# A change to a kernel

A Trainium2 kernel in raw Bass. Each change is traced through the code before it is run; then its result is given, and at the end why.

## The inputs

The reference program's inputs, by name, type and shape:

~~~text
x: float32 [3125, 256]
src: int32 [103125]
dst: int32 [103125]
edge_attr_8: float32 [103125, 8]
edge_weight: float32 [103125]
L0_gnn_Wq: float32 [256, 256]
L0_gnn_Wk: float32 [256, 256]
L0_gnn_Wv: float32 [256, 256]
L0_gnn_Wo: float32 [256, 256]
L0_ffn_router_w1: float32 [256, 128]
L0_ffn_router_b1: float32 [128]
L0_ffn_router_w2: float32 [128, 6]
L0_ffn_router_b2: float32 [6]
L0_ffn_expert_w1: float32 [6, 256, 256]
L0_ffn_expert_b1: float32 [6, 256]
L0_ffn_expert_w2: float32 [6, 256, 256]
L0_ffn_expert_b2: float32 [6, 256]
L0_ffn_expert_w3: float32 [6, 256, 256]
L0_ffn_expert_b3: float32 [6, 256]
L1_gnn_weight: float32 [256, 256]
L1_gnn_attn_l: float32 [4, 64]
L1_gnn_attn_r: float32 [4, 64]
L1_ffn_Wr: float32 [256, 8]
L1_ffn_br: float32 [8]
L1_ffn_W1: float32 [8, 256, 256]
L1_ffn_b1: float32 [8, 256]
L1_ffn_g1: float32 [8, 256]
L1_ffn_be1: float32 [8, 256]
L1_ffn_m1: float32 [8, 256]
L1_ffn_v1: float32 [8, 256]
L1_ffn_W2: float32 [8, 256, 256]
L1_ffn_b2: float32 [8, 256]
L1_ffn_g2: float32 [8, 256]
L1_ffn_be2: float32 [8, 256]
L1_ffn_m2: float32 [8, 256]
L1_ffn_v2: float32 [8, 256]
L1_ffn_Wo: float32 [8, 256, 256]
L1_ffn_bo: float32 [8, 256]
L2_gnn_W: float32 [2, 128, 256]
L2_gnn_b: float32 [2, 128]
L2_gnn_a: float32 [2, 256]
L2_ffn_weight: float32 [256, 256]
L2_ffn_bias: float32 [256]
L3_gnn_W: float32 [256, 256]
L3_gnn_b: float32 [256]
L3_ffn_gamma: float32 [256]
L3_ffn_beta: float32 [256]
L3_ffn_Wr: float32 [256, 8]
L3_ffn_br: float32 [8]
L3_ffn_W1: float32 [8, 256, 512]
L3_ffn_b1: float32 [8, 512]
L3_ffn_W2: float32 [8, 512, 256]
L3_ffn_b2: float32 [8, 256]
~~~

## The kernel

This version passes the check below. Parts that the changes do not touch are left out, as marked.

~~~python
import concourse.bass as bass
from concourse import mybir
from contextlib import ExitStack
fp32 = mybir.dt.float32
i32 = mybir.dt.int32
bf16 = mybir.dt.bfloat16
ALU = mybir.AluOpType
ACT = mybir.ActivationFunctionType
AX = mybir.AxisListType
P = 128
N = 3125
F = 256
E = 103125
TILES = -(-N // P)
NP = TILES * P
GROUP = 5
# ... lines 17 to 22 left out
    def sb(self, name, shape, dt=fp32):
        return self.ctx.enter_context(self.nc.sbuf_tensor(f"{self.name}_{name}", shape, dt))
    def ps(self, name, shape, dt=fp32):
        return self.ctx.enter_context(self.nc.psum_tensor(f"{self.name}_{name}", shape, dt))
    def sem(self, name):
        self.sems.append(self.nc.alloc_semaphore(f"{self.name}_{name}"))
        return self.sems[-1]
# ... lines 30 to 32 left out
def rows(dram, g, n):
    return dram[bass.ds(g * n, n), :].rearrange("(t p) d -> p t d", p=P)
# ... lines 35 to 37 left out
    return bass.IndirectOffsetOnAxis(ap=ap, axis=0)
# ... lines 39 to 41 left out
    row = rows_to.shape[2] if rows_to is not None else sum(o.shape[1] for o in out_drams)
# ... lines 43 to 46 left out
        ident = s.sb("ident", [P, P])
        w = s.sb("w", [P, 2, row])
        bias = s.sb("bias", [P, row]) if bias_dram is not None else None
# ... lines 50 to 59 left out
        prod = s.sb("prod", [P, F]) if dots else None
        og = [s.sb(f"og{v}", [P, GROUP, row]) for v in range(2)] if rows_to is None else None
        tp = s.ps("tp", [P, 3 * 512])
        po = [s.ps(f"po{i}", [P, 1024]) for i in range(2)]
# ... lines 64 to 70 left out
        const_loaded = s.sem("const_loaded")
# ... lines 72 to 81 left out
        tile_out = s.sem("tile_out")
        stored = [s.sem(f"stored{v}") for v in range(2)]
# ... lines 84 to 281 left out
MIX = 4
def moe_phase(nc, name, ident_dram, left, right, x_dram, mixed_dram, out_dram, router, gate, w1, hidden_act, w2, w3, b3,
              beside, inner_norm=None):
    Ex, _, H = w1.shape
    MB = H // P
    deep = w2 is not None
    KC = 2 if deep else MB
    halves = [(0, 3), (3, GROUP)]
# ... lines 290 to 292 left out
        ident = s.sb("ident", [P, P])
# ... lines 294 to 316 left out
        score = s.sb("score", [P, TILES, MIX])
# ... lines 318 to 331 left out
        acc = s.sb("acc", [P, GROUP, F])
        before = s.sb("before", [P, Ex, Ex])
# ... lines 334 to 340 left out
        total = s.sb("total", [P, TILES])
        if gate != "softmax":
            sel = s.sb("sel", [P, TILES, Ex])
            over = s.sb("over", [P, TILES, Ex, Ex])
# ... lines 345 to 349 left out
        const_loaded = s.sem("const_loaded")
# ... lines 351 to 380 left out
        stored = s.sem("stored")
# ... lines 382 to 708 left out
PAIR = 2 * P
REGION = NP + PAIR
SLABS = 3
ROW = F + 4
TARGET_ROW, CHOICE, AHEAD, SHARE = F, F + 1, F + 2, F + 3
def sparse_moe_phase(nc, name, ident_dram, before_dram, x_dram, out_dram, sorted_dram, router, gate, w1, act_1, b1,
                     w2, b2, w3, b3, inner_norm=None, slab=None, clear=None):
    Ex, _, H = w1.shape
    MB = H // P
# ... lines 718 to 720 left out
    BLOCKS = TILES + Ex
# ... lines 722 to 727 left out
    with ExitStack() as ctx:
        s = Scope(nc, ctx, name)
        ident = s.sb("ident", [P, P])
# ... lines 731 to 766 left out
        prior = s.sb("prior", [P, Ex, Ex])
# ... lines 768 to 771 left out
        over_all = s.sb("over", [P, GROUP, Ex, Ex])
# ... lines 773 to 786 left out
        ends = s.sb("ends", [P, Ex])
        shift = s.sb("shift", [P, Ex])
        count = s.sb("count", [P, BLOCKS + 1], i32)
# ... lines 790 to 796 left out
        rows_of = s.sb("rows_of", [P, Ex], i32)
        total = s.sb("total", [P, 1], i32)
# ... lines 799 to 820 left out
        const_loaded = s.sem("const_loaded")
# ... lines 822 to 885 left out
        def blocks_of(eng, run, loaded=None):
# ... lines 887 to 903 left out
        with nc.Block() as block:
# ... lines 905 to 982 left out
                def wait_apart(sem, value):
                    pool.wait_ge(sem, value)
                    pool.sem_inc(pool_waited, 1)
# ... lines 986 to 1004 left out
            def _(act):
# ... lines 1006 to 1011 left out
                for step in range(PARTS + 1):
# ... lines 1013 to 1019 left out
                    if step < PARTS:
# ... lines 1021 to 1026 left out
                        if routed:
                            for i, (t0, t1) in enumerate(halves(step)):
                                act.wait_ge(router_hidden, HALVES[step] + i + 1)
                                act.activation(rh[:, t0 * P:t1 * P], pA[i][:, 0:(t1 - t0) * P], ACT.Relu,
                                               bias=rb1[:, 0:1]).then_inc(router_act, 1)
# ... lines 1032 to 1036 left out
                def run(e, b):
                    for j in range(HID):
                        act.wait_ge(hidden_product, b * HID + (j + 1))
                        if j < MB:
                            to, bias = h1[:, j, :], ha[:, e, j:j + 1]
                        else:
                            to, bias = h2[:, j - MB, :], hb[:, e, j - MB:j - MB + 1]
# ... lines 1044 to 1046 left out
            def _(pe):
# ... lines 1048 to 1124 left out
                def turn():
# ... lines 1126 to 1159 left out
            def _(dve):
                def norm(g):
# ... lines 1162 to 1164 left out
                    for i in range(norms):
                        of = x if i == 0 else xn
# ... lines 1167 to 1188 left out
                def choose(g):
                    mine, n = of_part(g), size(g)
                    wide, pairs = [P, n, Ex], [P, n, Ex, Ex]
                    z, z2, ex, top, both = (v[:, 0:n] for v in (z_all, z2_all, ex_all, top_all, both_all))
                    over, same, numbered = (v[:, 0:n] for v in (over_all, same_all, numbered_all))
# ... lines 1194 to 1403 left out
R = 8
SETS = 4
LAG = 2
SLOTS = 64
MAIN = SLOTS // R
ALL_TILES = TILES + 3
N_EXTRA, EXTRA_BASE = 0, 1
NODE, START, DEGREE, TARGET = 0, 1, 2, 3
EDGE_ROWS = -(-E // P)
BUCKETS = P
HEADS = 8
HD = F // HEADS
MSG = HEADS * (HD + 1)
STATE = MSG + HEADS
EDGE = 1 + HEADS
BIG = 1e30
SCALE = float(HD) ** 0.5
ALL_BODIES = TILES * MAIN + 2 * SETS + SETS
def find_edges(nc, s, perm, edges_dram, edges):
# ... lines 1423 to 1433 left out
    def compute(dve, g):
# ... lines 1435 to 1445 left out
        bias = edges[:].bitcast(fp32)[:, mine, :, 1:EDGE]
# ... lines 1447 to 1450 left out
def front_phase(nc, name, a, ends_dram, keys_dram, order_dram, perm, counts, natural, place, main_bodies, edges, kv_dram,
                q_dram):
    with ExitStack() as ctx:
        s = Scope(nc, ctx, name)
        before = s.sb("before", [P, P])
# ... lines 1456 to 1459 left out
        ends = s.sb("ends", [P, EDGE_ROWS], i32)
# ... lines 1461 to 1465 left out
        row = s.sb("row", [P, TILES], i32)
# ... lines 1467 to 1476 left out
        keys = run[:].bitcast(i32).rearrange("p b k -> p (b k)").rearrange("p (k b) -> p k b", b=P)
        mine = s.sb("mine", [P, BUCKETS])
        total = s.sb("total", [P, BUCKETS])
# ... lines 1480 to 1489 left out
        ident = s.sb("ident", [P, P])
        w = s.sb("w", [P, 2, 3 * F])
        rows_in = [s.sb(f"rows_in{v}", [P, GROUP, F]) for v in range(2)]
        stats = s.sb("stats", [P, GROUP, 6])
        mv = s.sb("mv", [P, GROUP, 2])
        std = s.sb("std", [P, GROUP])
        rstd = s.sb("rstd", [P, GROUP])
# ... lines 1497 to 1503 stand in the diff
        po = [s.ps(f"po{v}", [P, 1024]) for v in range(2)]
        ends_loaded = s.sem("ends_loaded")
        before_loaded = s.sem("before_loaded")
        pool_set = s.sem("pool_set")
# ... lines 1508 to 1519 left out
        const_loaded = s.sem("const_loaded")
# ... lines 1521 to 1527 left out
        tile_out = s.sem("tile_out")
        stored = [s.sem(f"stored{v}") for v in range(2)]
# ... lines 1530 to 1532 left out
        with nc.Block() as block:
            @block.sync
            def _(sp):
                sp.dma_start(ends[:], across(ends_dram, EDGE_ROWS)).then_inc(ends_loaded, 16)
                def load(g):
                    sp.dma_start(rows_in[g % 2][:], rows(a["x"], g, GROUP * P)).then_inc(rows_loaded[g], 16)
                load(0)
                sp.dma_start(ident[:], a["ident"]).then_inc(const_loaded, 16)
                for at, m in enumerate((a["L0_gnn_Wk"], a["L0_gnn_Wv"], a["L0_gnn_Wq"])):
                    sp.dma_start(w[:, :, at * F:(at + 1) * F], m.rearrange("(k p) n -> p k n", p=P)).then_inc(const_loaded, 16)
# ... lines 1543 to 1550 left out
            def _(pool):
                pool.iota(node[:], [[P, ALL_TILES]], base=0, channel_multiplier=1)
                pool.iota(apart[:], [[-1, P]], base=0, channel_multiplier=1, allow_small_or_imprecise_dtypes=True)
                pool.iota(iota_bucket[:], [[1, BUCKETS]], base=0, channel_multiplier=0, allow_small_or_imprecise_dtypes=True)
# ... lines 1555 to 1560 stand in the diff
                pool.drain()
                pool.memset(again[:, :, 0:1], 0.0)
                pool.drain().then_inc(pool_set, 1)
                for k in range(TILES):
                    if k % GROUP == 0:
                        pool.wait_ge(row_ready, k // GROUP + 1)
                    pool.indirect_dma_start(out=keys[:, k, :], out_offset=None, in_=keys_dram,
                                            in_offset=rows_at(row[:, k:k + 1])).then_inc(keys_loaded[k // GROUP], 16)
# ... lines 1569 to 1574 left out
                pool.partition_all_reduce(most[:], degf[:], P, bass.bass_isa.ReduceOp.max).then_inc(most_ready, 1)
# ... lines 1576 to 1578 left out
            def _(act):
                def deviate(g):
                    act.wait_ge(var_ready, g + 1)
                    act.activation(std[:], mv[:, :, 1], ACT.Sqrt, bias=epsb[:, 0:1]).then_inc(std_ready, 1)
                def copy_turned(g):
# ... lines 1584 to 1586 left out
                    act.activation(xT[g % 2][:].rearrange("p t k n -> p (t k n)"), tp[:, 0:2 * GROUP * P],
                                   ACT.Copy).then_inc(xT_ready, 1)
                def take(g, t):
                    at = g * GROUP + t
# ... lines 1591 to 1597 stand in the diff
                deviate(1)
                for g in range(GROUPS):
                    take(g, 0)
                    take(g, 1)
# ... lines 1602 to 1606 left out
                        deviate(2)
                    if g == 2:
                        deviate(4)
# ... lines 1610 to 1617 stand in the diff
            def _(pe):
                def turn(g):
                    pe.wait_ge(xn_ready, g + 1)
                    if g >= 1:
                        pe.wait_ge(xT_ready, g)
                    for t in range(GROUP):
                        for k in range(2):
                            c = (t * 2 + k) * P
                            last = nc.tensor.transpose(tp[:, c:c + P], xn[g % 2][:, t, k * P:(k + 1) * P], ident[:])
                    last.then_inc(turned, 1)
                def product(g, t):
                    at = g * GROUP + t
                    if at >= 2:
                        pe.wait_ge(tile_out, at - 1)
# ... lines 1632 to 1647 left out
                pe.wait_ge(const_loaded, 64)
# ... lines 1649 to 1663 left out
            def _(dve):
# ... lines 1665 to 1672 left out
                def scale(g):
# ... lines 1674 to 1743 left out
                for g in range(GROUPS):
                    of = run[:, :, tiles_of(g)]
# ... lines 1746 to 1775 left out
                dve.tensor_scalar(main_bodies[:], bodies[:, 0:TILES], float(MAIN), None, ALU.min)
                dve.tensor_scalar(table[:, :, N_EXTRA], bodies[0:1, :], float(MAIN), 0.0, ALU.subtract, ALU.max)
# ... lines 1778 to 1787 left out
                scale(4)
                for g in range(GROUPS):
                    mark_unused(dve, g)
# ... lines 1791 to 1809 stand in the diff
        past = all_got[:].rearrange("p s r f -> p (s r f)")[:, 0:ALL_BODIES * TILES]\
# ... lines 1811 to 1867 stand in the diff
                def wait_apart(sem, value):
                    pool.wait_ge(sem, value)
                    pool.sem_inc(pool_waited, 1)
                wait_apart(plan_ready, 1)
# ... lines 1872 to 1942 stand in the diff
                    dve.tensor_scalar(groups[:], groups[:], SETS.bit_length() - 1, None, ALU.logical_shift_right)
                    dve.tensor_reduce(tile[:], past[:], AX.X, ALU.add)
                    dve.drain()
                    dve.tensor_tensor(past[:], past[:], over(main_bodies[:], every, "p (a t) -> p a t", a=1), ALU.mult)
                    dve.drain()
                    dve.tensor_reduce(turn[:], past[:], AX.X, ALU.add)
# ... lines 1949 to 2013 stand in the diff
        edge = s.sb("edge", [P, 1], i32)
# ... lines 2015 to 2022 stand in the diff
        record_ready = s.sem("record_ready")
        own_loaded = s.sem("own_loaded")
        state_loaded = s.sem("state_loaded")
# ... lines 2026 to 2031 left out
        stored = s.sem("stored")
        pool_waited = s.sem("pool_waited")
        def slots(eng, body):
            total = eng.value_load(counts[0:1, (ALL_TILES - 1) * 2 + EXTRA_BASE:(ALL_TILES - 1) * 2 + EXTRA_BASE + 1],
                                   min_val=0, max_val=E)
            with eng.If(total > 0):
                with eng.Fori(0, TILES) as t:
# ... lines 2039 to 2042 left out
        with nc.Block() as block:
            @block.gpsimd
            def _(pool):
                def tile(t, n, base):
                    pool.wait_ge(record_ready, t + 1)
                    pool.sem_inc(pool_waited, 1)
                    pool.indirect_dma_start(out=own[:], out_offset=None, in_=q_dram,
                                            in_offset=rows_at(record[:, NODE:NODE + 1])).then_inc(own_loaded, 16)
                    pool.dma_start(state[:], state_dram[bass.ds(t * P, P), :]).then_inc(state_loaded, 16)
                    with pool.Fori(0, n * R) as i:
                        at = base * R + i + 1
                        pool.wait_ge(edge_ready, at)
                        pool.sem_inc(pool_waited, 1)
# ... lines 2056 to 2058 left out
                        pool.sem_inc(pool_waited, 1)
# ... lines 2060 to 2062 left out
                    pool.sem_inc(pool_waited, 1)
                    pool.dma_start(state_dram[bass.ds(t * P, P), :], state[:]).then_inc(stored, 16)
                    pool.wait_ge(stored, t * 16 + 16)
                slots(pool, tile)
            @block.scalar
            def _(act):
                def tile(t, n, base):
                    with act.Fori(0, n * R) as i:
                        at = base * R + i + 1
                        act.wait_ge(shifted, at)
                        act.activation(weight[:].rearrange("p a h -> p (a h)"), score[:].rearrange("p a h -> p (a h)"),
                                       ACT.Exp).then_inc(weight_ready, 1)
                slots(act, tile)
            @block.vector
            def _(dve):
                sums = state[:, 0:MSG].rearrange("p (h d) -> p h d", h=HEADS)
                peak = state[:, MSG:STATE]
                def over(ap, n):
                    return ap.rearrange("p (h a) -> p h a", a=1).to_broadcast([P, HEADS, n])
                def tile(t, n, base):
                    dve.tensor_copy(record[:].rearrange("p (a c) -> p a c", a=1), perm[:, bass.ds(t, 1), :])
# ... lines 2084 to 2090 left out
                    dve.tensor_scalar(edgef[:], edgef[:], float(SLOTS), None, ALU.add)
                    dve.drain()
                    with dve.Fori(0, n * R) as i:
                        at = base * R + i + 1
                        dve.tensor_scalar(edge[:], edgef[:], float(E), None, ALU.min)
                        dve.drain().then_inc(edge_ready, 1)
                        dve.tensor_tensor(taken[:], edgef[:], endf[:], ALU.is_lt)
                        dve.drain()
# ... lines 2099 to 2107 stand in the diff
                        dve.tensor_scalar(score[:, 0, :], score[:, 0, :], taken[:, 0:1], pen[:, 0:1], ALU.mult, ALU.add)
                        dve.drain()
                        dve.tensor_tensor(top[:], score[:, 0, :], peak, ALU.max)
                        dve.drain()
                        dve.tensor_tensor(score[:, 0, :], score[:, 0, :], top[:], ALU.subtract)
                        dve.tensor_tensor(score[:, 1, :], peak, top[:], ALU.subtract)
                        dve.drain().then_inc(shifted, 1)
                        dve.tensor_copy(peak, top[:])
# ... lines 2116 to 2127 stand in the diff
def own_rows(nc, s, loaded, state_dram, place, natural):
    raw = s.sb("raw", [P, TILES, STATE])
    degree = s.sb("degree", [P, TILES])
    inv = s.sb("inv", [P, GROUP, HEADS])
    def gather(pool):
        for k in range(TILES):
            pool.indirect_dma_start(out=raw[:, k, :], out_offset=None, in_=state_dram[0:NP, :],
                                    in_offset=rows_at(place[:, k:k + 1])).then_inc(loaded[k // GROUP], 16)
    def normalize(dve, g, to, ready):
# ... lines 2137 to 2139 left out
        sums = raw[:, g * GROUP:(g + 1) * GROUP, 0:MSG].rearrange("p t (h d) -> p t h d", h=HEADS)
        dve.reciprocal(inv[:], sums[:, :, :, HD])
# ... lines 2142 to 2151 left out
DENSE = 22
LATE = TILES - DENSE
# ... lines 2154 to 2157 left out
def find_slots(nc, s, natural, links_dram, slots, cell_at, cell_of):
    low, high, weight = slots[:, 0], slots[:, 1], slots[:, 2]
# ... lines 2160 to 2164 left out
    late = slice(DENSE, TILES)
# ... lines 2166 to 2170 left out
    source = s.sb("source", [P, LATE, SLOTS])
# ... lines 2172 to 2209 left out
    def find_cells(dve):
        wide = [P, LATE, SLOTS]
# ... lines 2212 to 2239 left out
def add_cells(s, tables, cell_at, cell_of, rounds):
    added = [[s.sem(f"cells_added{j}_{t}") for t in range(LATE)] for j in range(2)]
    pool_waited = s.sem("cells_waited")
    def run(pool):
        issued = [0, 0]
        for i, j in rounds:
            for t in range(LATE):
                if issued[j] > 0:
                    pool.wait_ge(added[j][t], issued[j] * 16)
                    pool.sem_inc(pool_waited, 1)
# ... lines 2250 to 2253 left out
        for j in range(2):
            for t in range(LATE):
                if issued[j] > 0:
                    pool.wait_ge(added[j][t], issued[j] * 16)
                    pool.sem_inc(pool_waited, 1)
    return run
def table_phase(nc, name, a, slots, count_rows, weight_slabs, xt_dram, left, right_rows, beside):
# ... lines 2261 to 2263 left out
    BOTH = 2 * TILES
    HALF = CHUNK // 2
    AHEAD = 4
    TURNS = -(-BOTH // CHUNK)
    with ExitStack() as ctx:
        s = Scope(nc, ctx, name)
        ident = s.sb("ident", [P, P])
# ... lines 2271 to 2289 left out
        const_loaded = s.sem("const_loaded")
# ... lines 2291 to 2309 left out
        with nc.Block() as block:
            @block.sync
            def _(sp):
                sp.dma_start(ident[:], a["ident"]).then_inc(const_loaded, 16)
# ... lines 2314 to 2342 left out
            def _(dve):
# ... lines 2344 to 2355 left out
                def build(i, v):
# ... lines 2357 to 2362 left out
                    for c in range(CHUNKS):
                        at = slice(c * CHUNK, (c + 1) * CHUNK)
                        to = spread[c % AHEAD]
# ... lines 2366 to 2404 left out
            def _(act):
                def read(i, v):
                    act.wait_ge(slab_stored, i * 16 + 16)
                    for c in range(CHUNKS):
                        act.wait_ge(pairs_summed, i * CHUNKS + (c + (AHEAD + 1)))
                        at = slice(c * CHUNK, (c + 1) * CHUNK)
                        of = p_pair[c % 2][:, :, 0:HALF * 2 * BOTH].rearrange("p b (r n) -> p n b r", r=HALF)
# ... lines 2412 to 2422 left out
def spill_phase(nc, name, perm, counts, src_dram, weight_dram, count_table, weight_table):
    with ExitStack() as ctx:
# ... lines 2425 to 2434 left out
        source = s.sb("source", [P, 1], i32)
        weight = s.sb("weight", [P, 1])
# ... lines 2437 to 2448 left out
        def slots(eng, body):
            total = eng.value_load(counts[0:1, (ALL_TILES - 1) * 2 + EXTRA_BASE:(ALL_TILES - 1) * 2 + EXTRA_BASE + 1],
                                   min_val=0, max_val=E)
# ... lines 2452 to 2522 left out
def edge_phase(nc, name, h, number, cells_of, x_dram, out_dram):
    HEADS = 2
    HD = F // HEADS
    C = HD + 1
    PER = 512 // C
    PASSES = 3
    BLOCKS = -(-TILES // PASSES)
    BANKS = -(-BLOCKS * HEADS // PER)
    passes = [(b, min(b + BLOCKS, TILES)) for b in range(0, TILES, BLOCKS)]
    with ExitStack() as ctx:
# ... lines 2533 to 2540 left out
        fade = s.sb("fade", [P, TILES, HEADS])
# ... lines 2542 to 2560 left out
        out_ready = s.sem("out_ready")
        stored = s.sem("stored")
        def rows_of(dram, b0, b1):
            return dram[b0 * P:b1 * P, :].rearrange("(k p) n -> p k n", p=P)
        with nc.Block() as block:
            @block.sync
            def _(sp):
                for n, (b0, b1) in enumerate(passes):
                    if n > 0:
                        sp.wait_ge(out_ready, n)
                        sp.dma_start(rows_of(out_dram, *passes[n - 1]), x[:, 0:passes[n - 1][1] - passes[n - 1][0], :])\
                            .then_inc(stored, 16)
                        sp.wait_ge(stored, 16 * n)
                    sp.dma_start(x[:, 0:b1 - b0, :], rows_of(x_dram, b0, b1)).then_inc(x_loaded, 16)
                sp.wait_ge(out_ready, PASSES)
                sp.dma_start(rows_of(out_dram, *passes[-1]), x[:, 0:passes[-1][1] - passes[-1][0], :]).then_inc(stored, 16)
                sp.wait_ge(stored, 16 * PASSES)
            @block.gpsimd
            def _(pool):
                pool.memset(zero[:], 0.0)
                pool.drain().then_inc(zero_set, 1)
                for k in range(GROUP):
                    pool.sem_inc(cell_used[k], 1)
                pool.sem_inc(exps_used, 2)
                pool.sem_inc(edge_used, 2)
            @block.scalar
            def _(act):
                act.activation(fade[:], h[:, :, F + HEADS:F + 2 * HEADS], ACT.Exp, scale=-0.2).then_inc(fade_ready, 1)
                act.wait_ge(rows_ready, 1)
                for n, (b0, b1) in enumerate(passes):
                    w = (b1 - b0) * P
                    with act.Fori(0, GROUPS) as g:
                        for k in range(GROUP):
# ... lines 2594 to 2596 left out
                            for v in range(HEADS):
                                act.wait_ge(exps_used, (g * GROUP + (n * TILES + k)) * HEADS + (v + 1))
                                act.activation(steep[v][:, 0:w], number[:, v, b0 * P:b1 * P], ACT.Exp, scale=-0.8,
                                               bias=minus[:, bass.ds(g * GROUP + k, 1), v]).then_inc(exps_ready, 1)
                    act.wait_ge(low_ready, n + 1)
                    act.activation(low[:, 0:(b1 - b0) * F], low[:, 0:(b1 - b0) * F], ACT.Exp).then_inc(low_exp, 1)
            @block.tensor
            def _(pe):
                pe.wait_ge(zero_set, 1)
                pe.wait_ge(rows_ready, 1)
                for n, (b0, b1) in enumerate(passes):
# ... lines 2608 to 2612 left out
                    with pe.Fori(0, GROUPS) as g:
                        for k in range(GROUP):
                            for v in range(HEADS):
                                pe.wait_ge(edge_ready, (g * GROUP + (n * TILES + k)) * HEADS + (v + 1))
                                of = edge[v]
                                for b in range(b1 - b0):
                                    unit = b * HEADS + v
                                    to = unit // PER * 512 + unit % PER * C
# ... lines 2621 to 2629 left out
            def _(dve):
# ... lines 2631 to 2653 left out
                for n, (b0, b1) in enumerate(passes):
# ... lines 2655 to 2682 left out
                    for u0, u1, of in parts(0, HD):
                        dve.tensor_tensor(value[:, u0:u1, :], of,
                                          inv[:, u0:u1].rearrange("p (u a) -> p u a", a=1).to_broadcast([P, u1 - u0, HD]),
                                          ALU.mult)
                    dve.drain().then_inc(sums_read, 1)
                    dve.tensor_scalar(low[:, 0:units * HD], vf, 0.0, None, ALU.min).then_inc(low_ready, 1)
# ... lines 2689 to 2691 left out
                    dve.scalar_tensor_tensor(xf, low[:, 0:units * HD], -1.0, xf, ALU.add, ALU.add)
                    dve.drain().then_inc(out_ready, 1)
def build_program(nc, a, out):
    def dram(name, shape, dt=fp32):
# ... lines 2696 to 2702 stand in the diff
    by_expert = dram("by_expert", (8 * REGION, ROW))
    count_table = dram("count_table", (TABLE_TILES * P * NP, 1))
    weight_table = dram("weight_table", (TABLE_TILES * P * NP, 1))
    count_rows = count_table.rearrange("(r c) a -> r (c a)", c=NP)
    weight_slabs = weight_table.rearrange("(t p n) a -> t p (n a)", p=P, n=NP)
    with nc.sbuf_tensor("perm", [P, ALL_TILES, 4], i32) as perm, \
            nc.sbuf_tensor("counts", [1, ALL_TILES * 2], i32) as counts, \
# ... lines 2710 to 2712 left out
        with nc.sbuf_tensor("edges", [P, TILES, SLOTS, EDGE], i32) as edges:
            front_phase(nc, "front", a, a["dst_ends"], a["dst_key"], order, perm, counts, natural, place, main_bodies, edges,
                        kv, q)
            attention_phase(nc, "gnn0", a, perm, main_bodies, edges, kv, q, state)
        overflow_phase(nc, "over", perm, counts, a["edges"], kv, q, state)
# ... lines 2718 to 2721 left out
        with nc.sbuf_tensor("cell_at", [P, 2, LATE, SLOTS], i32) as cell_at, \
# ... lines 2723 to 2725 left out
            with nc.sbuf_tensor("left", [P, TILES, F + 8], fp32) as left, \
                    nc.sbuf_tensor("right", [P, TILES, F + 8], fp32) as right:
                with nc.sbuf_tensor("slots", [P, 3, SLOT_TILES, SLOTS], fp32) as slots:
# ... lines 2729 to 2789 left out
~~~

## The check

Each version is built for the chip and then run in the instruction-level simulator with its race detector on. The run must end, and the outputs must be finite and agree with the reference within bounds. A version can fail by a data race, a semaphore race, a deadlock, NaN or inf, wrong values, a read of memory that it has not written, or a refusal by the build. The simulator fills memory that was never written with NaN and refuses most reads of bytes that still belong to an earlier tile.

## Change 1, to the kernel above

~~~diff
--- before.py
+++ after.py
@@ -1497,7 +1497,7 @@
         epsb = s.sb("epsb", [P, 1])
         xn = [s.sb(f"xn{v}", [P, GROUP, F]) for v in range(2)]
         xT = [s.sb(f"xT{v}", [P, GROUP, 2, P]) for v in range(2)]
-        og = [s.sb(f"og{v}", [P, GROUP, 3 * F]) for v in range(2)]
+        og = [s.sb(f"og{v}", [P, GROUP, 3 * MSG]) for v in range(2)]
         p_order = s.ps("p_order", [P, 512])
         p_next, p_count = p_order[:, 0:P], p_order[:, P:3 * P]
         tp = s.ps("tp", [P, 3 * 512])
@@ -1555,6 +1555,8 @@
                 pool.memset(epsb[:], EPS)
                 pool.memset(ones[:], 1.0)
                 pool.memset(onesf[:], 1.0)
+                for v in range(2):
+                    pool.memset(og[v][:].rearrange("p t (h d) -> p (t h) d", d=HD + 1)[:, :, HD], 1.0)
                 pool.memset(spare[:], 0)
                 pool.memset(start[:, TILES:TILES + 1], float(E))
                 pool.memset(again[:], 1.0)
@@ -1591,7 +1593,9 @@
                     act.wait_ge(product_ready, at + 1)
                     if t == 0 and g >= 2:
                         act.wait_ge(stored[g % 2], 32 * (g // 2))
-                    act.activation(og[g % 2][:, t, :], po[at % 2][:, 0:3 * F], ACT.Copy).then_inc(tile_out, 1)
+                    to = og[g % 2][:, t, :].rearrange("p (h d) -> p h d", d=HD + 1)
+                    act.activation(to[:, :, 0:HD], po[at % 2][:, 0:3 * F].rearrange("p (h d) -> p h d", d=HD),
+                                   ACT.Copy).then_inc(tile_out, 1)
                 act.wait_ge(pool_set, 1)
                 deviate(0)
                 copy_turned(0)
@@ -1610,8 +1614,8 @@
                     for t in range(2, GROUP):
                         take(g, t)
                     act.wait_ge(tile_out, GROUP * g + GROUP)
-                    act.dma_start(rows(kv_dram, g, GROUP * P), og[g % 2][:, :, 0:2 * F]).then_inc(stored[g % 2], 16)
-                    act.dma_start(rows(q_dram, g, GROUP * P), og[g % 2][:, :, 2 * F:3 * F]).then_inc(stored[g % 2], 16)
+                    act.dma_start(rows(kv_dram, g, GROUP * P), og[g % 2][:, :, 0:2 * MSG]).then_inc(stored[g % 2], 16)
+                    act.dma_start(rows(q_dram, g, GROUP * P), og[g % 2][:, :, 2 * MSG:3 * MSG]).then_inc(stored[g % 2], 16)
                 for v in range(2):
                     act.wait_ge(stored[v], 32 * len(range(v, GROUPS, 2)))
             @block.tensor
@@ -1791,19 +1795,16 @@
 def attention_phase(nc, name, a, perm, main_bodies, edges, kv_dram, q_dram, state_dram):
     with ExitStack() as ctx:
         s = Scope(nc, ctx, name)
-        q = s.sb("q", [P, TILES, F])
-        all_got = s.sb("got", [P, SETS, R, 2 * F])
+        q = s.sb("q", [P, TILES, MSG])
+        all_got = s.sb("got", [P, SETS, R, 2 * MSG])
         got = [all_got[:, k] for k in range(SETS)]
         index = [s.sb(f"index{k}", [P, R], i32) for k in range(SETS)]
-        prod = [s.sb(f"prod{v}", [P, R, HEADS, HD + 1]) for v in range(2)]
-        msg = [s.sb(f"msg{k}", [P, R, HEADS, HD]) for k in range(SETS)]
-        weight = [s.sb(f"weight{k}", [P, R, HEADS]) for k in range(SETS)]
-        weight_sum = s.sb("weight_sum", [P, HEADS])
+        prod = s.sb("prod", [P, R, HEADS, HD])
         score = [s.sb(f"score{v}", [P, R + 1, HEADS]) for v in range(2)]
         keep = [s.sb(f"keep{k}", [P, HEADS]) for k in range(SETS)]
-        out = [s.sb(f"out{k}", [P, STATE]) for k in range(SETS)]
-        peak = [out[k][:, MSG:STATE] for k in range(SETS)]
+        acc = s.sb("acc", [P, TILES + 1, STATE])
         ident = s.sb("ident", [P, P])
+        scaled = s.sb("scaled", [P, P])
         number = s.sb("number", [P, ALL_BODIES])
         ones = s.sb("ones", [P, TILES])
         ends = s.sb("ends", [P, TILES])
@@ -1811,57 +1812,51 @@
             .rearrange("p (b t) -> p b t", t=TILES)
         tile = s.sb("tile", [P, ALL_BODIES])
         turn = s.sb("turn", [P, ALL_BODIES])
-        first = s.sb("first", [P, ALL_BODIES])
-        tile_of = s.sb("tile_of", [P, ALL_BODIES], i32)
+        tile_of = s.sb("tile_of", [P, LAG + ALL_BODIES], i32)
         piece_of = s.sb("piece_of", [P, ALL_BODIES], i32)
+        done_at = s.sb("done_at", [P, TILES], i32)
         groups = s.sb("groups", [P, 1], i32)
         p_msg = [s.ps(f"p_msg{k}", [P, 512]) for k in range(SETS)]
-        p_both = [s.ps(f"p_both{v}", [P, 512]) for v in range(2)]
-        p_q = [p_both[v][:, 0:F] for v in range(2)]
-        p_weight = [p_both[v][:, F:F + R * HEADS] for v in range(2)]
+        p_q = [s.ps(f"p_q{v}", [P, 512]) for v in range(2)]
+        p_weight = [s.ps(f"p_weight{v}", [P, 512]) for v in range(2)]
         const_loaded = s.sem("const_loaded")
+        scaled_ready = s.sem("scaled_ready")
         number_set = s.sem("number_set")
         plan_ready = s.sem("plan_ready")
         q_loaded = s.sem("q_loaded")
         index_ready = s.sem("index_ready")
         gathered = [s.sem(f"gathered{k}") for k in range(SETS)]
-        released = [s.sem(f"released{k}") for k in range(SETS)]
+        summed = [s.sem(f"summed{k}") for k in range(SETS)]
         pool_waited = s.sem("pool_waited")
         staged = s.sem("staged")
         shifted = s.sem("shifted")
         weights_ready = s.sem("weights_ready")
         keep_ready = s.sem("keep_ready")
-        summed = s.sem("summed")
+        msg_ready = s.sem("msg_ready")
         out_ready = s.sem("out_ready")
         stored = s.sem("stored")
-        all_stored = s.sem("all_stored")
         bias = edges[:].bitcast(fp32).rearrange("p t s c -> p (t s) c")
         source = edges[:].rearrange("p t s c -> p (t s) c")
         def group_count(eng):
             return eng.value_load(groups[0:1, 0:1], min_val=1, max_val=TILES * MAIN // SETS)
+        def piece(eng, b):
+            return eng.value_load(piece_of[0:1, bass.ds(b, 1)], min_val=0, max_val=TILES * MAIN - 1)
         with nc.Block() as block:
             @block.sync
             def _(sp):
                 sp.dma_start(ident[:], a["ident"]).then_inc(const_loaded, 16)
                 sp.wait_ge(plan_ready, 1)
-                with sp.Fori(0, group_count(sp)) as g:
-                    for k in range(SETS):
-                        b = g * SETS + k
-                        t = sp.value_load(tile_of[0:1, bass.ds(b, 1)], min_val=0, max_val=TILES)
-                        sp.wait_ge(out_ready, b + (LAG + 1))
-                        sp.wait_ge(stored, 16 * b + 16 * SETS)
-                        sp.dma_start(state_dram[bass.ds(t * P, P), :], out[k][:]).then_inc(stored, 16)
-                sp.wait_ge(stored, group_count(sp) * (16 * SETS) + 16 * SETS)
-                sp.sem_inc(all_stored, 1)
+                for t in range(TILES):
+                    finished = sp.value_load(done_at[0:1, t:t + 1], min_val=1, max_val=TILES * MAIN + LAG)
+                    sp.wait_ge(out_ready, finished)
+                    sp.dma_start(state_dram[t * P:(t + 1) * P, :], acc[:, t, :]).then_inc(stored, 16)
+                sp.wait_ge(stored, 16 * TILES)
             @block.gpsimd
             def _(pool):
                 pool.iota(number[:], [[1, ALL_BODIES]], base=0, channel_multiplier=0, allow_small_or_imprecise_dtypes=True)
                 pool.drain().then_inc(number_set, 1)
                 for k in range(SETS):
-                    pool.sem_inc(released[k], 1)
-                pool.sem_inc(stored, 16 * SETS)
-                pool.sem_inc(summed, LAG)
-                pool.sem_inc(keep_ready, 1)
+                    pool.sem_inc(summed[k], 1)
                 for k in range(TILES):
                     pool.indirect_dma_start(out=q[:, k, :], out_offset=None, in_=q_dram,
                                             in_offset=rows_at(perm[:, k, NODE:NODE + 1])).then_inc(q_loaded, 16)
@@ -1872,71 +1867,59 @@
                 with pool.Fori(0, group_count(pool)) as g:
                     for k in range(SETS):
                         wait_apart(index_ready, g * SETS + (k + 1))
-                        wait_apart(released[k], g + 1)
+                        wait_apart(summed[k], g + 1)
                         for r in range(R):
                             pool.indirect_dma_start(out=got[k][:, r, :], out_offset=None, in_=kv_dram,
                                                     in_offset=rows_at(index[k][:, r:r + 1])).then_inc(gathered[k], 16)
             @block.scalar
             def _(act):
-                def piece(b):
-                    return act.value_load(piece_of[0:1, bass.ds(b, 1)], min_val=0, max_val=TILES * MAIN - 1)
-                def find_index(b, k):
-                    at = piece(b)
-                    act.activation(index[k][:], source[:, bass.ds(at * R, R), 0], ACT.Copy).then_inc(index_ready, 1)
-                def stage(b, v):
-                    at = piece(b)
-                    act.activation(p_q[v].rearrange("p (a n) -> p a n", a=1), q[:, bass.ds(at // MAIN, 1), :],
-                                   ACT.Copy, scale=SCALE)
-                    act.activation(prod[v][:, :, :, HD], bias[:, bass.ds(at * R, R), 1:EDGE], ACT.Copy).then_inc(staged, 1)
                 act.wait_ge(plan_ready, 1)
-                for k in range(SETS):
-                    find_index(k, k)
-                act.wait_ge(q_loaded, 16 * TILES)
-                stage(0, 0)
                 with act.Fori(0, group_count(act)) as g:
                     for k in range(SETS):
                         b, v = g * SETS + k, k % 2
                         act.wait_ge(shifted, b + 1)
-                        act.activation(p_weight[v], score[v][:, 0:R, :].rearrange("p r h -> p (r h)"),
+                        act.activation(p_weight[v][:, 0:R * HEADS], score[v][:, 0:R, :].rearrange("p r h -> p (r h)"),
                                        ACT.Exp).then_inc(weights_ready, 1)
-                        act.activation(score[1 - v][:, R, :], peak[k], ACT.Identity, bias=first[:, bass.ds(b + 1, 1)])
-                        act.activation(keep[k][:], score[v][:, R, :], ACT.Exp)
-                        act.activation(weight[k][:], score[v][:, 0:R, :], ACT.Exp).then_inc(keep_ready, 1)
-                        stage(b + 1, 1 - v)
-                        find_index(b + SETS, k)
+                        act.activation(keep[k][:], score[v][:, R, :], ACT.Exp).then_inc(keep_ready, 1)
             @block.tensor
             def _(pe):
+                def stage(b, v):
+                    rows_of = q[:, bass.ds(piece(pe, b) // MAIN, 1), :].rearrange("p a (h d) -> p (a h) d", h=HEADS)
+                    nc.tensor.matmul(p_q[v][:, 0:F], scaled[:], rows_of[:, :, 0:HD], start=True, stop=True).then_inc(staged, 1)
                 pe.wait_ge(const_loaded, 16)
+                pe.wait_ge(scaled_ready, 1)
                 pe.wait_ge(plan_ready, 1)
+                pe.wait_ge(q_loaded, 16 * TILES)
+                for v in range(2):
+                    stage(v, v)
                 with pe.Fori(0, group_count(pe)) as g:
                     for k in range(SETS):
-                        b = g * SETS + k
-                        pe.wait_ge(released[k], g + 2)
-                        pe.wait_ge(keep_ready, b + 2)
-                        for r in range(0, R, 2):
-                            last = nc.tensor.matmul(p_msg[k][:], ident[:],
-                                                    msg[k][:, r:r + 2].rearrange("p r h d -> p (r h d)"),
-                                                    start=(r == 0), stop=(r == R - 2))
-                        last.then_inc(summed, 1)
+                        b, v = g * SETS + k, k % 2
+                        pe.wait_ge(msg_ready, b + 1)
+                        stage(b + 2, v)
+                        for r in range(R):
+                            last = nc.tensor.matmul(p_msg[k][:, 0:MSG], ident[:], got[k][:, r, MSG:2 * MSG],
+                                                    start=(r == 0), stop=(r == R - 1))
+                        last.then_inc(summed[k], 1)
             @block.vector
             def _(dve):
                 def over(ap, shape, pattern, **kw):
                     return ap.rearrange(pattern, **kw).to_broadcast(shape)
+                def find_index(b, k):
+                    dve.tensor_copy(index[k][:], source[:, bass.ds(piece(dve, b) * R, R), 0]).then_inc(index_ready, 1)
                 def plan():
                     every = [P, ALL_BODIES, TILES]
                     dve.memset(ones[:], 1.0)
-                    dve.memset(score[0][:, R, :], -BIG)
-                    for k in range(SETS):
-                        dve.memset(out[k][:], 0.0)
-                        dve.memset(keep[k][:], 0.0)
+                    dve.memset(tile_of[:, 0:LAG], TILES)
                     for k in range(SETS - LAG, SETS):
                         dve.memset(p_msg[k][:], 0.0)
-                        dve.memset(weight[k][:], 0.0)
+                        dve.memset(keep[k][:], 0.0)
                     dve.drain()
                     dve.tensor_tensor_scan(ends[:], ones[:], main_bodies[:], 0.0, ALU.mult, ALU.add)
                     dve.drain()
                     dve.wait_ge(number_set, 1)
                     dve.tensor_scalar(groups[:], ends[:, TILES - 1:TILES], float(SETS - 1), None, ALU.add)
+                    dve.tensor_scalar(done_at[:], ends[:], float(LAG), None, ALU.add)
                     dve.tensor_tensor(past[:], over(number[:], every, "p (b a) -> p b a", a=1),
                                       over(ends[:], every, "p (a t) -> p a t", a=1), ALU.is_ge)
                     dve.drain()
@@ -1949,65 +1932,74 @@
                     dve.drain()
                     dve.tensor_tensor(turn[:], number[:], turn[:], ALU.subtract)
                     dve.drain()
-                    dve.tensor_scalar(first[:], turn[:], 0.0, -BIG, ALU.is_equal, ALU.mult)
                     dve.scalar_tensor_tensor(turn[:], tile[:], float(MAIN), turn[:], ALU.mult, ALU.add)
                     dve.drain()
                     dve.tensor_scalar(piece_of[:], turn[:], float(TILES * MAIN - 1), None, ALU.min)
-                    dve.tensor_copy(tile_of[:], tile[:])
+                    dve.tensor_copy(tile_of[:, LAG:], tile[:])
                     dve.drain().then_inc(plan_ready, 1)
-                def by_head(ap):
-                    return ap[:, 0:MSG].rearrange("p (h d) -> p h d", h=HEADS)
-                def keep_part(k):
-                    dve.tensor_reduce(weight_sum[:], weight[k % SETS][:].rearrange("p r h -> p h r"), AX.X, ALU.add)
-                    dve.tensor_tensor(by_head(out[k % SETS]), by_head(out[(k - 1) % SETS]),
+                def sums_of(t):
+                    return acc[:, bass.ds(t, 1), 0:MSG].rearrange("p a (h d) -> p (a h) d", h=HEADS)
+                def peak_of(t):
+                    return acc[:, bass.ds(t, 1), MSG:STATE].rearrange("p a h -> p (a h)")
+                def tile_at(b):
+                    return dve.value_load(tile_of[0:1, bass.ds(b, 1)], min_val=0, max_val=TILES)
+                def fade(t, k):
+                    dve.tensor_tensor(sums_of(t), sums_of(t),
                                       over(keep[k % SETS][:], [P, HEADS, HD + 1], "p (h a) -> p h a", a=1), ALU.mult)
-                def add_sums(k, count):
-                    of = by_head(out[k % SETS])
-                    halves = p_msg[k % SETS][:].rearrange("p (r h d) -> p r h d", r=2, h=HEADS)
-                    dve.drain()
-                    dve.tensor_tensor(of[:, :, HD], of[:, :, HD], weight_sum[:], ALU.add)
-                    dve.wait_ge(summed, count)
-                    for i in range(2):
-                        dve.tensor_tensor(of[:, :, 0:HD], of[:, :, 0:HD], halves[:, i], ALU.add)
-                        last = dve.drain()
-                    last.then_inc(out_ready, 1)
+                def add_sums(t, k, times):
+                    dve.wait_ge(summed[k % SETS], times)
+                    dve.drain()
+                    dve.tensor_tensor(sums_of(t), sums_of(t),
+                                      p_msg[k % SETS][:, 0:MSG].rearrange("p (h d) -> p h d", h=HEADS), ALU.add)\
+                        .then_inc(out_ready, 1)
                 plan()
+                for k in range(SETS):
+                    find_index(k, k)
+                dve.wait_ge(const_loaded, 16)
+                dve.tensor_scalar(scaled[:], ident[:], SCALE, None, ALU.mult).then_inc(scaled_ready, 1)
+                dve.memset(acc[:, :, 0:MSG], 0.0)
+                dve.memset(acc[:, :, MSG:STATE], -BIG)
+                dve.drain()
                 with dve.Fori(0, group_count(dve)) as g:
                     for k in range(SETS):
                         b, v = g * SETS + k, k % 2
-                        keys = got[k][:, :, 0:F].rearrange("p r (h d) -> p r h d", h=HEADS)
-                        values = got[k][:, :, F:2 * F].rearrange("p r (h d) -> p r h d", h=HEADS)
-                        wide = [P, R, HEADS, HD]
+                        keys = got[k][:, :, 0:MSG].rearrange("p r (h d) -> p r h d", h=HEADS)[:, :, :, 0:HD]
+                        values = got[k][:, :, MSG:2 * MSG].rearrange("p r (h d) -> p r h d", h=HEADS)
                         dve.wait_ge(gathered[k], g * (16 * R) + 16 * R)
                         dve.wait_ge(staged, b + 1)
-                        dve.tensor_tensor(prod[v][:, :, :, 0:HD], keys,
-                                          over(p_q[v], wide, "p (a h d) -> p a h d", a=1, h=HEADS), ALU.mult)
+                        dve.tensor_tensor(prod[:], keys, over(p_q[v][:, 0:F], [P, R, HEADS, HD], "p (a h d) -> p a h d", a=1, h=HEADS),
+                                          ALU.mult)
+                        t, late = tile_at(b + LAG), tile_at(b)
+                        at = piece(dve, b)
+                        dve.tensor_copy(score[v][:, R, :], peak_of(t))
+                        find_index(b + SETS, k)
                         dve.drain()
                         dve.tensor_reduce(score[v][:, 0:R, :].rearrange("p r h -> p (r h)"),
-                                          prod[v][:].rearrange("p r h d -> p (r h) d"), AX.X, ALU.add)
-                        dve.drain()
-                        dve.wait_ge(keep_ready, b + 1)
-                        dve.wait_ge(stored, 16 * b + 16)
-                        dve.tensor_reduce(peak[k], score[v][:].rearrange("p r h -> p h r"), AX.X, ALU.max)
-                        dve.drain()
-                        dve.tensor_tensor(score[v][:], score[v][:], over(peak[k], [P, R + 1, HEADS], "p (a h) -> p a h", a=1),
+                                          prod[:].rearrange("p r h d -> p (r h) d"), AX.X, ALU.add)
+                        dve.drain()
+                        dve.tensor_tensor(score[v][:, 0:R, :], score[v][:, 0:R, :], bias[:, bass.ds(at * R, R), 1:EDGE], ALU.add)
+                        dve.drain()
+                        dve.tensor_reduce(peak_of(t), score[v][:].rearrange("p r h -> p h r"), AX.X, ALU.max)
+                        dve.drain()
+                        dve.tensor_tensor(score[v][:], score[v][:], over(peak_of(t), [P, R + 1, HEADS], "p (a h) -> p a h", a=1),
                                           ALU.subtract).then_inc(shifted, 1)
-                        keep_part(k - LAG)
+                        fade(late, k - LAG)
                         dve.wait_ge(weights_ready, b + 1)
-                        dve.tensor_tensor(msg[k][:], values,
-                                          over(p_weight[v], wide, "p (r h a) -> p r h a", h=HEADS, a=1),
-                                          ALU.mult).then_inc(released[k], 1)
-                        add_sums(k - LAG, b + 1)
+                        dve.tensor_tensor(values, values,
+                                          over(p_weight[v][:, 0:R * HEADS], [P, R, HEADS, HD + 1], "p (r h a) -> p r h a",
+                                               h=HEADS, a=1), ALU.mult).then_inc(msg_ready, 1)
+                        add_sums(late, k - LAG, g + (2 if k >= LAG else 1))
                 total = group_count(dve) * SETS
-                for late in range(LAG):
-                    dve.wait_ge(keep_ready, total + 1)
-                    keep_part(late - LAG)
-                    add_sums(late - LAG, total + (late + 1))
+                for end in range(LAG):
+                    late = tile_at(total + end)
+                    dve.wait_ge(keep_ready, total)
+                    fade(late, end - LAG)
+                    add_sums(late, end - LAG, group_count(dve) + 1)
 def overflow_phase(nc, name, perm, counts, edges_dram, kv_dram, q_dram, state_dram):
     with ExitStack() as ctx:
         s = Scope(nc, ctx, name)
         record = s.sb("record", [P, 4], i32)
-        own = s.sb("own", [P, F])
+        own = s.sb("own", [P, MSG])
         state = s.sb("state", [P, STATE])
         edgef = s.sb("edgef", [P, 1])
         endf = s.sb("endf", [P, 1])
@@ -2015,8 +2007,8 @@
         taken = s.sb("taken", [P, 1])
         pen = s.sb("pen", [P, 1])
         one_edge = s.sb("one_edge", [P, EDGE], i32)
-        row = s.sb("row", [P, 2 * F])
-        prod = s.sb("prod", [P, F])
+        row = s.sb("row", [P, 2 * MSG])
+        prod = s.sb("prod", [P, MSG])
         score = s.sb("score", [P, 2, HEADS])
         top = s.sb("top", [P, HEADS])
         weight = s.sb("weight", [P, 2, HEADS])
@@ -2099,9 +2091,10 @@
                         dve.tensor_scalar(pen[:], taken[:], 1.0, BIG, ALU.subtract, ALU.mult)
                         dve.tensor_scalar(edgef[:], edgef[:], 1.0, None, ALU.add)
                         dve.wait_ge(row_loaded, at * 16)
-                        dve.scalar_tensor_tensor(prod[:], row[:, 0:F], SCALE, own[:], ALU.mult, ALU.mult)
-                        dve.drain()
-                        dve.tensor_reduce(score[:, 0, :], prod[:].rearrange("p (h d) -> p h d", h=HEADS), AX.X, ALU.add)
+                        dve.scalar_tensor_tensor(prod[:], row[:, 0:MSG], SCALE, own[:], ALU.mult, ALU.mult)
+                        dve.drain()
+                        dve.tensor_reduce(score[:, 0, :], prod[:].rearrange("p (h d) -> p h d", h=HEADS)[:, :, 0:HD], AX.X,
+                                          ALU.add)
                         dve.drain()
                         dve.tensor_tensor(score[:, 0, :], score[:, 0, :], one_edge[:].bitcast(fp32)[:, 1:EDGE], ALU.add)
                         dve.drain()
@@ -2116,12 +2109,10 @@
                         dve.wait_ge(weight_ready, at)
                         dve.tensor_tensor(sums, sums, over(weight[:, 1, :], HD + 1), ALU.mult)
                         dve.tensor_tensor(prod[:].rearrange("p (h d) -> p h d", h=HEADS),
-                                          row[:, F:2 * F].rearrange("p (h d) -> p h d", h=HEADS), over(weight[:, 0, :], HD),
-                                          ALU.mult)
-                        dve.drain()
-                        dve.tensor_tensor(sums[:, :, 0:HD], sums[:, :, 0:HD], prod[:].rearrange("p (h d) -> p h d", h=HEADS),
-                                          ALU.add)
-                        dve.tensor_tensor(sums[:, :, HD], sums[:, :, HD], weight[:, 0, :], ALU.add)
+                                          row[:, MSG:2 * MSG].rearrange("p (h d) -> p h d", h=HEADS),
+                                          over(weight[:, 0, :], HD + 1), ALU.mult)
+                        dve.drain()
+                        dve.tensor_tensor(sums, sums, prod[:].rearrange("p (h d) -> p h d", h=HEADS), ALU.add)
                         dve.drain()
                     dve.drain().then_inc(tile_done, 1)
                 slots(dve, tile)
@@ -2696,7 +2687,7 @@
         return nc.dram_tensor(name, shape, dt, kind="Internal").ap()
     ident = a["ident"]
     order = dram("order", (NP, 4), i32)
-    kv, q = dram("kv", (NP, 2 * F)), dram("q", (NP, F))
+    kv, q = dram("kv", (NP, 2 * MSG)), dram("q", (NP, MSG))
     state = dram("state", ((TILES + 1) * P, STATE))
     xs = [a["x"]] + [dram(f"x{i}", (NP, F)) for i in range(1, 6)]
     xt = dram("xt", (NP, F + 8))
~~~

### Trace

1. The diff in order.
   - Front: `og` grows to `[P, 5, 792]`. Pool sets column `HD` of every head to 1.0. `take` writes 24 heads of 32 into rows of 33. The stores carry 528 and 264 columns.
   - Attention buffers: `q`, `got` widen. `msg`, `weight`, `weight_sum`, `out`, `first` go. `acc [P, 26, 272]`, `scaled`, `done_at` arrive, and `tile_of` is shifted by LAG. PSUM becomes `p_msg` x4, `p_q` x2, `p_weight` x2.
   - Semaphores: `released`, `all_stored` go. `summed` becomes four, `msg_ready` and `scaled_ready` are new.
   - SP: 25 stores gated by `done_at`. ACT: only the exponentials. PE: q staging and the sum over `got`. DVE: index, bias, peak, fade and add in `acc`.
   - Overflow: `own`, `row`, `prod` use MSG rows. DRAM `kv`, `q` widen.

2. Front ones column. The view `"p t (h d) -> p (t h) d"` has 792 = 24*33, so t and h merge, and `[:, :, HD]` is 120 elements per partition. The memsets stand before two drains, the second with `then_inc(pool_set, 1)`. ACT runs `act.wait_ge(pool_set, 1)` before any `take`, and its stores follow. `take` writes `0:HD` only, so both buffers keep their ones for all five groups. Heads 0-7 are K, 8-15 V, 16-23 Q, as the weights load. `stored` still gains 32 per group, matching the unchanged waits.

3. Space. PSUM is 4+2+2 = 8 banks, exactly the 16 KiB per partition. SBUF in attention: edges 57600, q 26400, got 67584, acc 28288, prod 8192, and small buffers of about 7.4 KB. The total is near 195.5 KB, well below about 208 KiB. `past` needs 212*25 = 5300 floats of 16896. Front grows by 960 bytes, and its total cannot be formed from the printed lines.

4. `summed[k]`. Pool adds 1 to each before its gathers. Pool at g waits for g+1: g=0 is met by the seed, g=1 needs PE's first increment, g=49 needs 50. DVE at k=0, g=0 waits `summed[2] >= 1` and reads `p_msg[2]`, zeroed by `plan`. At k=2, g=0 it waits `summed[0] >= 2`, the seed plus PE's body 0. At k=0, g=1 it waits `summed[2] >= 2`, body 2. The tail waits G+1 for sets 2 and 3. Could the seed race with PE's increment? The seed precedes the gathers, then `gathered`, then DVE, then `msg_ready`, then PE, so a chain orders them.

5. `got[k]`. DVE multiplies `values` in place, increments `msg_ready` on that instruction, and PE reads after `pe.wait_ge(msg_ready, b + 1)`. The next gather waits for PE's increment. The ones column becomes the weight and is freshly gathered next time. The matmul has N=264, inside one bank, with `start` at r=0.

6. `index[k]`. Four initial writes give `index_ready` 4; body b adds one to reach b+5. Pool needs b+1, and body 4 needs 5, given in body 0. The overwrite in body b follows `gathered[k] >= 128(g+1)`, the full count, so the eight gathers have finished reading it. The last piece read is 203 of 212. DVE's register loads follow the drain ending `plan`.

7. Staging. `stage(0)`, `stage(1)` give `staged` 2; body b gives b+3 after `msg_ready` b+1. DVE needs b+1. The write of `p_q[v]` for b+2 follows the DVE read in body b, since drains and the message product lie between. `scaled` waits for ident, and PE waits `scaled_ready`. Rows of q wait `q_loaded` 400. The moving operand is 8x32 = 256 elements, matching the output. No cycle forms: body 0 needs only the initial stages, gathers and indices.

8. The removed `dve.wait_ge(keep_ready, b + 1)`. What orders ACT's `keep[k]` of body b-2 before `fade` in body b? In body b-1 DVE waited `weights_ready >= b`, posted by ACT's exponential of body b-1, which is issued after the keep exponential of body b-2. The Trainium skill's PSUM page calls the ScalarE queue strict FIFO; that alone is about issue. The kernel's former `p_q` write likewise had only the next ACTIVATE's `staged` increment behind it, which shows the checker's treatment of this pattern. The same chain covers DVE rewriting `score[v]` after ACT read it in body b-2. In the tail, `keep_ready >= total` covers the last two directly. In the other direction, ACT rewrites `keep[k]` after `shifted`, two bodies past the fade and beyond several drains.

9. DVE dependencies in a body: prod, drain, reduce, drain, bias add, drain, peak reduce, drain, subtract. `peak_of(t)` copied into `score` was written in the previous body before a drain. `fade` follows the last `add_sums` with four drains between. `add_sums` drains after `fade`. Each pair is separated.

10. `p_weight[v]`: ACT writes it at b+2 after `shifted` b+3, beyond DVE's read at b. Adjacent bodies use separate banks. `p_msg[k]`: PE rewrites it at b+4 after `msg_ready` b+5, while DVE read it at b+2. No bank is shared at once.

11. Tile map. `tile_of[0:2]` is 25, so bodies 0 and 1 fade and add zeros in `acc[:, 25]`, with `keep[2]`, `keep[3]` zeroed. `t = tile_at(b+2)` is the tile of body b; `late = tile_at(b)` is that of b-2. Top index is 201 of 214. Padding bodies map to tile 25, which exists in `acc`. `acc` peaks start at -BIG, giving the same first fade of zero as the old `first` did.

12. SP. Body b raises `out_ready` to b+1 and finishes body b-2. Tile t's last body is ends-1, finished at count ends+2, which is `done_at`. The tail reaches total+2, maximum 202, within `max_val`. A tile without bodies stores its initial values after count 2. Nothing writes `acc[:, t]` afterwards. All 25 tiles are stored, and `own_rows` reads only `0:NP`. The final 400 is waited for in full.

13. Operand forms. `peak_of` and `sums_of` merge a size-1 dimension whose stride (272) is not the inner extent. How the builder treats that is not printed; the elements addressed are well defined and it is left open. No instruction has two PSUM tensor inputs.

14. Overflow. `prod` multiplies 264 columns but reduces `0:HD`. The value half times weight includes the ones column, so one add updates sums and normaliser together. A drain separates product from add. Row widths match DRAM.

15. Forecast: no fault was found. The riskiest access is `fade` reading `keep` without its own wait, closed by the previous body's `dve.wait_ge(weights_ready, b + 1)` and ACT's order. The size-1 merges and unprinted front space total remain small risks. A pass is expected.

Verdict before the run: it passes the check (chance of passing: 80 in 100).

### Result

The version failed with a data race.

~~~text
RaceCondition: Single-core race (core 0)
READ(gnn0_acc) without proper synchronization with prior op WRITE(gnn0_acc) which is DVE instruction #1388, but this READ is only synchronized with DVE instructions through #1387.
Prior Instruction I-2277 : DVE TensorTensor out=[dt.float32@gnn0_acc_set:R[DVE_tmp_2271][[7072, 128], [1, 264]]] in=[dt.float32@gnn0_acc_set:R[DVE_tmp_2271][[7072, 128], [1, 264]], dt.float32@gnn0_p_msg1_set:[[512, 128], [1, 264]]] op=AluOpType.add  update:S[gnn0_out_ready]++1
Current Instruction I-2305 : DVE TensorTensor out=[dt.float32@gnn0_acc_set:R[DVE_tmp_2310][[7072, 128], [1, 264]]] in=[dt.float32@gnn0_acc_set:R[DVE_tmp_2310][[7072, 128], [1, 264]], dt.float32@gnn0_keep2_set:[[8, 128], [1, 8], [0, 33]]] op=AluOpType.mult 
~~~

## Trying a fix

The message says that DVE multiplies `gnn0_acc` by `keep2` while only synchronized through #1387, one short of #1388, the add of `p_msg1` into the same 264 columns. In the loop, `add_sums(late, k - LAG, ...)` takes `p_msg1` at k=3. The next use of `keep2` in program order is the tail's `fade(late, end - LAG)` at end=0, and I-2305 standing after I-2277 fits that. The loop's own fade has four drains before it, but the tail has only `tile_at` and `dve.wait_ge(keep_ready, total)`, which waits for ACT. The new `add_sums` ends in the add, where the old one ended in a drain. Between the tail's two passes the same gap stands. A drain before the tail's fade, inside its loop, mends both; one in `add_sums` would also burden every body.

~~~diff
--- before.py
+++ after.py
@@ -1994,4 +1994,5 @@
                     late = tile_at(total + end)
                     dve.wait_ge(keep_ready, total)
+                    dve.drain()
                     fade(late, end - LAG)
                     add_sums(late, end - LAG, group_count(dve) + 1)
~~~

Each tail fade now follows a drain after the preceding add, for `keep2` and for `keep3`. The drain posts nothing, so `out_ready`, `summed` and `keep_ready` keep their counts, and no tile or space changes. It waits only for earlier DVE work, so no cycle can form. The message stops at the end of the attention phase, so what remains is a fault that this one hid in SP's last stores or in the overflow phase's wider rows, which read consistently. Chance of passing: 88 in 100.

The patched version passed the check.

The run confirms that the tail lacked a drain; the patched version was not run on a chip. The patch cures the fault. The cause's "only `tile_at` and `dve.wait_ge(keep_ready, total)`" leaves out `group_count(dve)`, which orders nothing here. The drain at end=1 was not tested alone. The end of `add_sums` is another place to mend.

## Why change 1 failed

Before the change, `last = dve.drain()` closed each addition in the old `add_sums`, which protected its tail. The rule comes from the message and from the Trainium skill's VectorE page: the automatic DRAIN does not make a same-engine read-after-write safe. A chip may therefore be exposed too. The stale reads measured there were a scalar operand and a tile's tail; this in-place form is not run.

The trace in hindsight. Step 9 went wrong by leaving out the tail. Its "`fade` follows the last `add_sums` with four drains between" holds inside the loop, but "Each pair is separated" does not hold for the tail's fades, where the count is zero.

Step 8 did visit the tail, but only for `keep`, step 4 only for `summed`, and step 12 only for the count of `out_ready`. Step 12's "after count 2" is also too narrow: it holds for a tile without bodies only where no body comes before it, and otherwise that tile waits for its `done_at`, ends+2. This had no part in the failure. Unrolling `for end in range(LAG)` would have shown add, wait, fade, with no drain. The removed `last = dve.drain()` was in the diff and was not listed as lost protection.

Step 15 then named the read of `keep` as the riskiest access. The patched version keeps that chain without a new wait in the loop, and passes the simulator. For the drains around `acc`, the forecast rested on a check of the loop body alone.

To carry over. When a rewrite drops a helper's drain after its last write, walk every call site again, above all the loop exit and each trip of the unrolled tail, for a same-engine read of what that helper wrote with neither a drain nor a wait on that write's semaphore between them.
